# A change to a kernel

A Trainium2 kernel in raw Bass. Each change is traced through the code before it is run; then its result is given, and at the end why.

## The inputs

From the reference program:

~~~python
kernel_name = 'mk_adaln_d1_jaxref_r4_3edea1'
~~~

The reference program's inputs, by name, type and shape:

~~~text
L0_attn_x: float32 [8, 1024, 256]
L0_attn_Wq: float32 [256, 256]
L0_attn_bq: float32 [256]
L0_attn_Wk: float32 [256, 256]
L0_attn_bk: float32 [256]
L0_attn_Wv: float32 [256, 256]
L0_attn_bv: float32 [256]
L0_attn_Wp: float32 [256, 256]
L0_attn_bp: float32 [256]
L0_ffn_wqkv: float32 [2, 256, 1536]
L0_ffn_q_scale: float32 [2, 64]
L0_ffn_k_scale: float32 [2, 64]
L0_ffn_wo: float32 [2, 512, 256]
L0_ffn_ln_g: float32 [2, 256]
L0_ffn_ln_b: float32 [2, 256]
L0_ffn_w1: float32 [2, 256, 1364]
L0_ffn_b1: float32 [2, 1364]
L0_ffn_w2: float32 [2, 682, 256]
L0_ffn_b2: float32 [2, 256]
L0_c: float32 [8, 256]
L0_wmod: float32 [256, 1536]
~~~

## The kernel

This version passes the check below. Parts that the changes do not touch are left out, as marked.

~~~python
from contextlib import ExitStack
import numpy as np
import concourse.bass as bass
from concourse import mybir
F32 = mybir.dt.float32
F32R = mybir.dt.float32r
BF16 = mybir.dt.bfloat16
I32 = mybir.dt.int32
ALU = mybir.AluOpType
ACT = mybir.ActivationFunctionType
AX = mybir.AxisListType
P = 128
B, T, C = 8, 1024, 256
# ... lines 14 to 16 left out
LN_EPS = 1e-5
# ... lines 18 to 44 left out
    def __init__(self, sems, nc, name, per, by=1):
        self.sem, self.per, self.by, self.seen = sems.enter_context(nc.semaphore(name)), per, by, 0
        sems.signals.append(self)
    def at(self, i, n):
        return i * (self.per * self.by) + ((self.per + n) * self.by + 1)
    def before(self, i, n):
        return self.at(i, n - self.per)
class Chain(Signal):
    def start(self, eng, i):
        self.eng, self.i, self.seen = eng, i, 0
    def step(self, ins):
        self.seen += 1
        ins.then_inc(self.sem, 1)
        self.eng.wait_ge(self.sem, self.at(self.i, self.seen))
    def end(self):
        assert self.seen == self.per, (self.seen, self.per)
# ... lines 61 to 64 left out
def newton_rsqrt(eng, chain, y, v, tmp):
    chain.step(eng.tensor_tensor(tmp, y, y, ALU.mult))
    chain.step(eng.scalar_tensor_tensor(out=tmp, in0=tmp, scalar=-0.5, in1=v, op0=ALU.mult, op1=ALU.mult))
    return eng.scalar_tensor_tensor(out=y, in0=tmp, scalar=1.5, in1=y, op0=ALU.add, op1=ALU.mult)
def modulation_stage(nc, sems, c_in, wmod, mod_dram):
    with ExitStack() as ctx:
        sb = lambda name, shape, dt=F32: ctx.enter_context(nc.sbuf_tensor(name, shape, dt))
# ... lines 72 to 169 left out
    start, rate, _ = PASS1_AT[g]
# ... lines 171 to 173 left out
def attention_stage(nc, sems, x_in, w_in, b_in, mod_dram, x1_dram, f_dram, parts_dram, max_dram, turns):
    with ExitStack() as ctx:
        sb = lambda name, shape, dt=F32: ctx.enter_context(nc.sbuf_tensor(name, shape, dt))
        ps = lambda name, shape, dt=F32: ctx.enter_context(nc.psum_tensor(name, shape, dt))
        sig = lambda name, per, by=1: Signal(sems, nc, name, per, by)
        plain = lambda name: sems.enter_context(nc.semaphore(name))
# ... lines 180 to 195 left out
        aggr = sb("a_aggr", [P, TB, 2])
        rstd = sb("a_rstd", [P, TB])
        var = sb("a_var", [P, TB])
        var_tmp = sb("a_var_tmp", [P, TB])
        h_hi = sb("a_h_hi", [P, CK, T], F32R)
        h_lo = sb("a_h_lo", [P, CK, T], F32R)
        qk = sb("a_qk", [P, 2 * CK, T])
# ... lines 203 to 217 left out
        ring = [ps(f"a_ring{n}", [P, 1024]) for n in range(2)]
# ... lines 219 to 221 left out
        NR, NU, NPREP = len(RING_FILLS), LAST * NUNIT, len(PREP_FILLS)
        NT = len(TERMS_Q)
        w_loaded = plain("a_w_loaded")
        const_made = plain("a_const_made")
        hi_split = plain("a_w_hi_split")
# ... lines 227 to 266 left out
        NORM_STEPS, MAXIMA_STEPS = 14, 5
        lead_steps = Chain(sems, nc, "a_lead_steps", NORM_STEPS + MAXIMA_STEPS)
        dve_steps = Chain(sems, nc, "a_dve_steps", 2 * NORM_STEPS + G1 * MAXIMA_STEPS + 2 * G1)
        pool_steps = Chain(sems, nc, "a_pool_steps", 2)
# ... lines 271 to 673 left out
                def take_values(p):
                    slot, full, read, k = ring_slot(("v", p))
                    dve.wait_ge(full.sem, full.at(ahead, k + 1))
                    for t in range(4):
                        ins = dve.tensor_tensor(v_t[:, 4 * p + t, :, 0:D1],
                                                slot[:, t * C:(t + 1) * C].rearrange("p (h d) -> p h d", d=D1),
                                                b_v[:, :].rearrange("p (h d) -> p h d", d=D1), ALU.add)
                    ins.then_inc(read.sem, 1)
# ... lines 682 to 796 left out
H2, D2, WIN = 8, 64, 128
NWIN = T // WIN
PAIRS = H2 // 2
NPP = NWIN * PAIRS
INNER = H2 * D2
HID = C * 4 * 2 // 3
HK = -(-HID // P)
HPAD = HK * P
HLAST = HID - (HK - 1) * P
QK_SCALE = 8.0
NORM_MIN = 1e-12
UNIT = 2
UT = UNIT * WIN
NU = NWIN // UNIT
# ... lines 811 to 815 left out
K_RING = 3
# ... lines 817 to 820 left out
def key_slots(w):
    slots = [u % K_RING for _, u in key_blocks(w)]
# ... lines 823 to 828 stand in the diff
    freqs = np.arange(T, dtype=f)[:, None] * (f(1.0) / f(10000.0) ** (half / f(D2)))[None, :]
    base = (half + f(0.4 * D2)) / f(1.4 * D2)
    scale = base[None, :] ** ((np.arange(T, dtype=f) - f(T // 2)) / f(WIN // 2))[:, None]
    two = lambda a, b: np.concatenate([a, b], axis=1).astype(f)
    cos, sin, scale = two(np.cos(freqs), np.cos(freqs)), two(-np.sin(freqs), np.sin(freqs)), two(scale, scale)
    return np.stack([cos * scale, sin * scale, cos / scale, sin / scale]).astype(f)
def plan_mlp():
    plan = {}
    put = lambda step, *piece: plan.setdefault(step, []).append(piece)
    for u, s in ((-1, FIRST), (0, 13), (1, 21), (2, 29)):
        put(s, "moments", u, None)
        put(s + 1, "norm", u, None)
        put(s + 2, "hT", u, None)
# ... lines 842 to 872 stand in the diff
            slots["ot"].append(("oT", (pp - MEET_LAG) // PAIRS))
        if 0 <= pp - OUT_LAG < NPP and (pp - OUT_LAG) % PAIRS == PAIRS - 1:
            slots["t"].append(("wo", (pp - OUT_LAG) // PAIRS))
    return slots
# ... lines 877 to 882 stand in the diff
        sb = lambda name, shape, dt=F32: ctx.enter_context(nc.sbuf_tensor(f"{pre}_{name}", shape, dt))
        ps = lambda name, shape, dt=F32: ctx.enter_context(nc.psum_tensor(f"{pre}_{name}", shape, dt))
        sig = lambda name, per, by=1: Signal(sems, nc, f"{pre}_{name}", per, by)
        plain = lambda name: sems.enter_context(nc.semaphore(f"{pre}_{name}"))
# ... lines 887 to 891 left out
        tab = sb("tab", [P, 2, 2, NWIN, D2])
        qk_scale = sb("qk_scale", [P, 2, D2])
        ln_g = sb("ln_g", [P, CK])
# ... lines 895 to 902 left out
# ... lines 903 to 911 stand in the diff
        var_log = sb("var_log", [P, UNIT])
        inv = sb("inv", [P, NWIN, 2 * H2])
        inv_tmp = sb("inv_tmp", [P, 2 * H2])
        scale_q = sb("scale_q", [P, NWIN, H2])
# ... lines 916 to 924 left out
        stats = sb("stats", [P, UNIT, 2, 6])
        aggr = sb("aggr", [P, UNIT, 2])
# ... lines 927 to 932 stand in the diff
        ag = sb("ag", [P, HK, 2, UT])
        hid_p = part("hid", [P, HK, UT])
        flat = lambda x, names: x.rearrange(f"p {names} -> p ({names})")
# ... lines 936 to 938 left out
        read = {n: sig(f"read_{n}", len(fills)) for n, fills in FILLS.items()}
        const_made = plain("const_made")
        stage_zero = plain("stage_zero")
        raw_loaded = [plain(f"raw_loaded{n}") for n in range(7)]
        hi_split = plain("hi_split")
# ... lines 944 to 947 left out
# ... lines 948 to 960 stand in the diff
# ... lines 961 to 964 left out
        pairs_met = sig("pairs_met", NPP)
# ... lines 966 to 974 left out
        hid_lo = sig("hid_lo", 2 * NU)
        b2_added = sig("b2_added", NU)
# ... lines 977 to 983 stand in the diff
# ... lines 984 to 992 left out
        sample_before = lambda i, closing: turns - 1 if closing or turns == 1 else (i + (turns - 1)) % turns
        blocks_of = lambda u: slice(UNIT * (u % NU), UNIT * (u % NU) + UNIT)
# ... lines 995 to 1001 stand in the diff
        pieces += [(w1_raw[n], w1_p[0][:, n, :, :], w1_p[1][:, n, :, :]) for n in range(CK)]
# ... lines 1003 to 1005 left out
# ... lines 1006 to 1012 stand in the diff
# ... lines 1013 to 1036 left out
                                 .rearrange("(p m) -> p m", m=1)).then_inc(small_loaded, 16)
# ... lines 1038 to 1043 stand in the diff
                for pp in range(FIRST, STEPS):
# ... lines 1045 to 1055 left out
                              .then_inc(f_loaded[u // 2].sem, 16)
# ... lines 1057 to 1063 stand in the diff
                            sp.wait_ge(read[name].sem, read[name].at(i, n + 1))
                        sp.dma_start(rows_of(f_out, before if u < 0 else i, u), fr[:, blocks_of(u), :])\
                          .then_inc(f_stored[u % NU].sem, 16)
# ... lines 1067 to 1078 left out
        def _(pool):
            for raw in w1_raw:
                pool.memset(raw[:, :, HID:HPAD], 0.0).then_inc(stage_zero, 1)
            pool.memset(fr[:, TB - UNIT:TB, :], 0.0).then_inc(stage_zero, 1)
            pool.memset(hs[:, :, :], 0.0).then_inc(stage_zero, 1)
            pool.memset(b1_c[:, :, :], 0.0).then_inc(stage_zero, 1)
            pool.memset(ident[:, :], 0.0).then_inc(const_made, 1)
            pool.memset(mask[:, :, :], 0.0).then_inc(const_made, 1)
            for t in turned:
# ... lines 1088 to 1094 stand in the diff
            pool.affine_select(out=m[:, 0:4:3, :], in_=m[:, 0:4:3, :], compare_op=ALU.is_ge, fill=MASKED,
                               base=0, pattern=[[0, 2], [1, WIN]], channel_multiplier=-1).then_inc(const_made, 1)
            pool.affine_select(out=m[:, 1:3, :], in_=m[:, 1:3, :], compare_op=ALU.is_ge,
                               fill=MASKED, base=0, pattern=[[0, 2], [-1, WIN]], channel_multiplier=1)\
                .then_inc(const_made, 1)
# ... lines 1100 to 1106 left out
            pool.wait_ge(lo_split, TAIL_PIECE + 1)
# ... lines 1108 to 1121 stand in the diff
                def share_out(pp):
                    lo = WIN if pp < PAIRS else 0
                    pool.wait_ge(share_done.sem, share_done.at(i, pp + 1))
                    weights = e[:, pp % E_RING, :, lo:]
# ... lines 1126 to 1132 stand in the diff
                        pool.wait_ge(normed.sem, normed.at(i, u + 2))
# ... lines 1134 to 1136 left out
                    elif piece == "product":
                        for half in range(2):
                            ms = slice(HK // 2 * half, HK // 2 * (half + 1))
                            pool.wait_ge(hid_hi.sem, hid_hi.at(i, 2 * (u + 1) + half + 1))
# ... lines 1141 to 1147 stand in the diff
                        pool.wait_ge(x1_loaded.sem, x1_loaded.at(i, u + 2))
# ... lines 1149 to 1152 left out
                        pool.tensor_tensor(rows, rows, x1_l[:, :, :], ALU.add).then_inc(finished.sem, 1)
                for pp in range(FIRST, STEPS):
# ... lines 1155 to 1166 stand in the diff
            for n, (raw, hi, lo) in enumerate(pieces):
                act.wait_ge(raw_loaded[n], 16 * n_loads[n])
                act.activation(hi, raw, ACT.Copy).then_inc(hi_split, 1)
# ... lines 1170 to 1193 stand in the diff
                    act.activation(q_p[0][:, w % 2, :, :].rearrange("p a t -> p (a t)"), src[:, :], ACT.Copy)\
                       .then_inc(q_hi.sem, 1)
                def take_k(w):
# ... lines 1197 to 1209 stand in the diff
                    for hh in range(2):
# ... lines 1211 to 1213 left out
                        ins = act.activation(weights, weights, ACT.Exp, scale=-1.0, bias=bias[:, pp, hh:hh + 1],
                                             accum_out=total[:, pp, hh:hh + 1])
                    ins.then_inc(exp_done.sem, 1)
                def inverse_root(done, k, seeded, out, src, log):
                    act.wait_ge(done.sem, done.at(i, k))
                    act_steps.step(act.activation(log, src, ACT.Ln))
                    act.activation(out, log, ACT.Exp, scale=-0.5).then_inc(seeded.sem, 1)
# ... lines 1221 to 1227 left out
                def piece_of_mlp(piece, u, m):
# ... lines 1229 to 1242 left out
                    elif piece == "product":
                        for half in range(2):
                            ms = slice(HK // 2 * half, HK // 2 * (half + 1))
                            act.wait_ge(multiplied.sem, multiplied.at(i, 2 * (u + 1) + half + 1))
                            act.activation(hid_p[0][:, ms, :], ag[:, ms, 0, :], ACT.Copy).then_inc(hid_hi.sem, 1)
                for pp in range(FIRST, STEPS):
                    if not closing:
                        if pp in (FIRST, F_LATER):
                            half = int(pp == F_LATER)
                            for c in range(CK):
# ... lines 1253 to 1279 stand in the diff
                    act_steps.end()
            def take_turned(eng, i, pp):
                name, n, k = FILL_AT[("et", pp)]
                eng.wait_ge(full[name].sem, full[name].at(i, k + 1))
                if pp >= 2:
                    eng.wait_ge(pairs_met.sem, pairs_met.at(i, pp - 1))
                lo = 1 if pp < PAIRS else 0
                dst = e_t[:, pp % 2, :, :].rearrange("p (h b) t -> p h b t", h=2)[:, :, lo:, :]
                src = bank[name][:, :].rearrange("p (h b t) -> p h b t", h=2, b=2)[:, :, lo:, :]
                eng.activation(dst, src, ACT.Copy).then_inc(read[name].sem, 1)
            loop(act, body)
        @block.tensor
        def _(pe):
# ... lines 1293 to 1300 stand in the diff
                    name, n, _ = FILL_AT[what]
# ... lines 1302 to 1314 left out
                def project(what, w):
                    if what == "q" and w % 4 == 0:
                        read_of(("fT", w // 4, 0))
                        read_of(("fT", w // 4, 1))
                    slot, done = fill((what, w))
                    at = INNER * "qkv".index(what)
                    for c in range(CK):
                        tok = slice(w * WIN + 1 - c, (w + 1) * WIN + 1 - c)
                        mm = three(slot[:, :], lambda a: turned[a][:, c, tok], lambda b: wqkv_p[b][:, c, at:at + INNER],
                                   c == 0, c == CK - 1)
                    mm.then_inc(done, 1)
                def turn_qk(what, w):
                    a = int(what == "kT")
                    if a:
                        pe.wait_ge(rotated.sem, rotated.at(i, w + 1))
                    else:
                        pe.wait_ge(summed_parts.sem, summed_parts.at(i, 2 * w + 1))
                    slot, done = fill((what, w))
                    for p in range(PAIRS):
                        mm = pe.transpose(slot[:, p * P:(p + 1) * P],
                                          qk_rot[:, a, 2 * p:2 * p + 2, :].rearrange("p h d -> p (h d)"),
                                          ident[:, :])
                    mm.then_inc(done, 1)
# ... lines 1338 to 1406 left out
                for pp in range(FIRST, STEPS):
# ... lines 1408 to 1429 stand in the diff
                        piece_of_mlp(*x)
            loop(pe, body)
        @block.vector
        def _(dve):
            for n, (raw, hi, lo) in enumerate(pieces):
# ... lines 1435 to 1480 stand in the diff
                    w, p = pp // PAIRS, pp % PAIRS
                    lo = WIN if w == 0 else 0
                    for hh in range(2):
                        name, _, _ = FILL_AT[("s", pp, hh)]
                        src, back = bank[name], read[name].sem
# ... lines 1486 to 1489 left out
                def query_lo(w):
                    src, back = wait_full(("qT", w))
                    dve.wait_ge(q_hi.sem, q_hi.at(i, w + 1))
                    hi, lo = (x[:, w % 2, :, :].rearrange("p a t -> p (a t)") for x in q_p)
                    dve.tensor_tensor(lo, src[:, :], hi.bitcast(F32), ALU.subtract).then_inc(back, 1)
                def key_lo(w):
                    src, back = wait_full(("kT", w))
                    dve.wait_ge(k_hi.sem, k_hi.at(i, w + 1))
                    hi, lo = (x[:, :, w % K_RING, :] for x in k_p)
                    dve.tensor_tensor(lo, src[:, :].rearrange("p (a t) -> p a t", a=PAIRS), hi.bitcast(F32),
                                      ALU.subtract).then_inc(back, 1)
# ... lines 1501 to 1520 left out
                    dve.tensor_tensor(o_p[1][:, :, :].rearrange("p a t -> p (a t)"), bank["ot"][:, :],
                                      o_p[0][:, :, :].rearrange("p a t -> p (a t)").bitcast(F32), ALU.subtract)\
                        .then_inc(read["ot"].sem, 1)
# ... lines 1524 to 1528 left out
                def moments(u):
# ... lines 1530 to 1533 left out
                    dve.wait_ge(shifted.sem, count(shifted, min(2 * (w + UNIT), 2 * NWIN - 1)))
                    for t in range(UNIT):
# ... lines 1536 to 1550 stand in the diff
                                                    ALU.subtract, ALU.mult)
                    ins.then_inc(normed.sem, 1)
                def piece_of_mlp(piece, u, m):
# ... lines 1554 to 1557 left out
                    elif piece == "hT":
# ... lines 1559 to 1563 left out
                        dve.sem_inc(back, 1)
                    elif piece == "ag":
                        if m == 0:
                            dve.wait_ge(hid_lo.sem, hid_lo.at(i, 2 * (u + 1)))
                        src, back = wait_full((piece, u, m))
                        dve.wait_ge(gelu_done.sem, gelu_done.at(i, HK * (u + 1) + m + 1))
# ... lines 1570 to 1576 stand in the diff
                        src, back = wait_full((piece, u, m))
                        dve.wait_ge(b2_added.sem, b2_added.at(i, u + 2))
                        rows = fr[:, blocks_of(u), :].rearrange("p t c -> p (t c)")
                        dve.tensor_tensor(rows, src[:, :], rows, ALU.add).then_inc(back, 1)
                def activated(pp, lo, hi):
                    for x in pieces_at(pp, closing):
                        if x[0] == "ag" and lo <= x[2] < hi:
                            piece_of_mlp(*x)
# ... lines 1585 to 1588 left out
                for pp in range(FIRST, STEPS):
                    if not closing:
# ... lines 1591 to 1594 left out
# ... lines 1595 to 1625 stand in the diff
# ... lines 1626 to 1631 left out
DEPTH = 2
def stage(nc, program, *args):
    with ExitStack() as ctx:
        sems = Semaphores(nc, ctx)
        program(nc, sems, *args)
        clear(nc, sems.all)
def build(nc, ins, tables, out, turns=B):
# ... lines 1639 to 1650 left out
        final = layer == DEPTH - 1
# ... lines 1652 to 1658 left out
    arrays, ins = {}, {}
    for name in _INS:
        arrays[f"in_{name}"] = np.ascontiguousarray(inputs[name])
        ins[name] = nc.dram_tensor(f"in_{name}", arrays[f"in_{name}"].shape, F32, kind="ExternalInput").ap()
# ... lines 1663 to 1668 left out
~~~

## The check

Each version is built for the chip and then run in the instruction-level simulator with its race detector on. The run must end, and the outputs must be finite and agree with the reference within bounds. A version can fail by a data race, a semaphore race, a deadlock, NaN or inf, wrong values, a read of memory that it has not written, or a refusal by the build. The simulator fills memory that was never written with NaN and refuses most reads of bytes that still belong to an earlier tile.

## Change 1, to the kernel above

~~~diff
--- before.py
+++ after.py
@@ -823,6 +823,7 @@
     return slice(slots[0], slots[-1] + 1, max(slots[-1] - slots[0], 1))
 STEPS = NPP + OUT_LAG
 F_LATER = FIRST + 3
+CONSTS = (3.0, -QK_SCALE / 4, LN_EPS)
 def rotary_tables():
     f = np.float32
     half = np.arange(0, D2, 2, dtype=f)
@@ -842,31 +843,38 @@
         for m in range(HK):
             put(s + 3, "ag", u, m)
         put(s + 4, "product", u, None)
-        put(s + 5 + int(u < 0), "w2", u, None)
+        put(s + 6, "w2", u, None)
     assert max(plan) < STEPS and sum(len(x) for x in plan.values()) == NU * (5 + HK)
     return plan
 MLP_AT = plan_mlp()
+PROJECTED_AT = (("q", -6), ("k", -5), ("v", 1))
+TURNED_AT = (("qT", -3), ("kT", -2))
+def window_at(pp, step):
+    w, p = divmod(pp - step, PAIRS)
+    return w if p == 0 and 0 <= w < NWIN else None
 def plan_fills():
-    slots = {name: [] for name in ("p", "t", "s0", "s1", "et", "ot", "m0", "m1")}
-    n_m = 0
+    slots = {name: [] for name in ("t", "s0", "s1", "et", "ot", "r0", "r1", "r2")}
+    n_r = 0
+    def ring(fill):
+        nonlocal n_r
+        slots[f"r{n_r % 3}"].append(fill)
+        n_r += 1
     for pp in range(FIRST, STEPS):
         if pp in (FIRST, F_LATER):
             slots["et"].append(("fT", int(pp == F_LATER), 0))
             slots["ot"].append(("fT", int(pp == F_LATER), 1))
-        for what, step in (("q", -6), ("k", -5), ("v", 0)):
+        for what, step in PROJECTED_AT:
             if (pp - step) % PAIRS == 0 and 0 <= (pp - step) // PAIRS < NWIN:
-                slots["p"].append((what, (pp - step) // PAIRS))
-        if pp % PAIRS == PAIRS - 1 and 0 <= (pp + 1) // PAIRS < NWIN:
-            slots["t"].append(("kT", (pp + 1) // PAIRS))
-        if pp % PAIRS == 2 and 0 <= (pp + 2) // PAIRS < NWIN:
-            slots["t"].append(("qT", (pp + 2) // PAIRS))
+                ring((what, (pp - step) // PAIRS))
+        for what, step in TURNED_AT:
+            if (pp - step) % PAIRS == 0 and 0 <= (pp - step) // PAIRS < NWIN:
+                slots["t"].append((what, (pp - step) // PAIRS))
         if 0 <= pp < NPP:
             for hh in range(2):
                 slots[f"s{hh}"].append(("s", pp, hh))
         for piece, u, m in sorted(MLP_AT.get(pp, ()), key=lambda x: x[0] == "hT"):
             if piece in ("ag", "w2", "hT"):
-                slots[f"m{n_m % 2}"].append((piece, u, m))
-                n_m += 1
+                ring((piece, u, m))
         if 0 <= pp - TURN_LAG < NPP:
             slots["et"].append(("et", pp - TURN_LAG))
         if 0 <= pp - MEET_LAG < NPP and (pp - MEET_LAG) % PAIRS == 0:
@@ -877,6 +885,8 @@
 FILLS = plan_fills()
 FILL_AT = {f: (name, n, sum(1 for x in fills[:n] if x[0] != "oT"))
            for name, fills in FILLS.items() for n, f in enumerate(fills)}
+CLOSING_AT = {f: (name, n, n) for name, fills in FILLS.items()
+              for n, f in enumerate([f for f in fills if f[0] in ("hT", "ag", "w2") and f[1] < 0])}
 def layer_stage(nc, sems, pre, f_in, f_out, tables, wqkv, qs, ks, wo, lg, lb, w1, b1, w2, b2, mod_dram, x1_dram, turns,
                 final):
     with ExitStack() as ctx:
@@ -903,9 +913,8 @@
         x1_l = sb("x1_l", [P, UNIT, C]) if final else None
         hs = sb("hs", [P, TB, P])
         turned = part("turned", [P, CK, T + 2])
-        qk = sb("qk", [P, 2, H2, D2])
+        sq = sb("sq", [P, 2, H2, D2])
         rot = sb("rot", [P, 2, H2, D2])
-        sq = rot[:, :, :, :].rearrange("p a h d -> p (a h) d")
         qk_rot = sb("qk_rot", [P, 2, H2, D2])
         sums = sb("sums", [P, NWIN, 2 * H2])
         logs = sb("logs", [P, 2 * H2])
@@ -927,6 +936,9 @@
         var = sb("var", [P, UNIT])
         var_tmp = sb("var_tmp", [P, UNIT])
         rstd = sb("rstd", [P, UNIT])
+        spare = sb("spare", [P, 1])
+        consts = sb("consts", [P, len(CONSTS), 2 * H2])
+        const = lambda value, n: consts[:, CONSTS.index(value), 0:n]
         hn = sb("hn", [P, UNIT, C])
         h_scaled = sb("h_scaled", [P, CK, UT])
         h_t = part("h_t", [P, CK, UT])
@@ -948,13 +960,16 @@
         gate_loaded = sig("gate_loaded", 1, 16)
         x1_loaded = sig("x1_loaded", NU, 16)
         f_hi = sig("f_hi", 4)
-        squared = sig("squared", NWIN)
+        squared = sig("squared", 2 * NWIN)
         summed = sig("summed", NWIN)
-        inv_done = sig("inv_done", NWIN)
+        sums_seen = sig("sums_seen", NWIN)
+        clipped = sig("clipped", NWIN)
         inv_seeded = sig("inv_seeded", NWIN)
+        scale_done = sig("scale_done", NWIN)
+        aggr_done = sig("aggr_done", NU)
         var_done = sig("var_done", NU)
         rstd_seeded = sig("rstd_seeded", NU)
-        turned_parts = sig("turned_parts", NWIN)
+        rstd_done = sig("rstd_done", NU)
         summed_parts = sig("summed_parts", 2 * NWIN)
         rotated = sig("rotated", NWIN)
         exp_done = sig("exp_done", NPP)
@@ -977,7 +992,8 @@
         gated = sig("gated", NU)
         finished = sig("finished", NU)
         f_stored = [sig(f"f_stored{u}", 1, 16) for u in range(NU)]
-        dve_steps = Chain(sems, nc, f"{pre}_dve_steps", 5 * NU + 4 * NWIN)
+        dve_steps = Chain(sems, nc, f"{pre}_dve_steps", NU)
+        pool_steps = Chain(sems, nc, f"{pre}_pool_steps", 3 * NU + 4 * NWIN)
         act_steps = Chain(sems, nc, f"{pre}_act_steps", NU + NWIN)
         prime(nc, sems.signals)
         block = ctx.enter_context(nc.Block())
@@ -995,7 +1011,7 @@
         rows_of = lambda dram, i, u: dram[i, UT * (u % NU):UT * (u % NU + 1), :].rearrange("(t p) c -> p t c", p=P)
         w1_raw = [x[:, 0:2 * HPAD].rearrange("p (a n) -> p a n", a=2) for x in (fr_flat, ag_flat)]
         wqkv_raw = [flat(e[:, :, :, :], "n h s")[:, 0:3 * INNER], flat(v[:, :, :, :], "w h d")]
-        wo_raw = flat(qk[:, :, :, :], "a h d").rearrange("p (k c) -> p k c", c=C)
+        wo_raw = flat(rot[:, :, :, :], "a h d").rearrange("p (k c) -> p k c", c=C)
         w2_raw = ag_flat[:, 2 * HPAD:2 * HPAD + (HK - 1) * C].rearrange("p (k c) -> p k c", c=C)
         w2_tail = flat(hs[:, 0:2, :], "t c")
         pieces = [(wqkv_raw[n], wqkv_p[0][:, n, :], wqkv_p[1][:, n, :]) for n in range(CK)]
@@ -1006,7 +1022,7 @@
         W1_PIECE, TAIL_PIECE = CK, 2 * CK
         n_loads = [2 if W1_PIECE <= n < TAIL_PIECE else 1 for n in range(len(pieces))]
         NSMALL = 4 + 2 + 2 + 4 + 1
-        n_const = 8 + int(final)
+        n_const = 8 + len(CONSTS) + int(final)
         @block.sync
         def _(sp):
             for n in range(CK):
@@ -1038,6 +1054,7 @@
             sp.dma_start(b2_r[:, 0, :], b2.partition_broadcast(P)).then_inc(small_loaded, 16)
             def body(i, closing=False):
                 before = sample_before(i, closing)
+                spot = CLOSING_AT if closing else FILL_AT
                 if final:
                     sp.wait_ge(finished.sem, finished.before(i, NU))
                     sp.dma_start(x1_l[:, :, :], rows_of(x1_dram, before, -1)).then_inc(x1_loaded.sem, 16)
@@ -1057,7 +1074,7 @@
                     for piece, u, m in pieces_at(pp, closing):
                         if piece != "w2":
                             continue
-                        name, n, _ = FILL_AT[(piece, u, m)]
+                        name, n, _ = spot[(piece, u, m)]
                         if final:
                             sp.wait_ge(finished.sem, finished.at(i, u + 2))
                         else:
@@ -1088,7 +1105,9 @@
                 pool.memset(t[:, :, 0:1].bitcast(F32), 0.0).then_inc(const_made, 1)
             if final:
                 pool.memset(gate_r[:, :, :], 0.0).then_inc(const_made, 1)
-            pool.wait_ge(const_made, 4 + int(final))
+            for n, value in enumerate(CONSTS):
+                pool.memset(consts[:, n, :], value).then_inc(const_made, 1)
+            pool.wait_ge(const_made, 4 + len(CONSTS) + int(final))
             pool.affine_select(out=ident[:, :], in_=ident[:, :], compare_op=ALU.not_equal, fill=1.0, base=0,
                                pattern=[[-1, P]], channel_multiplier=1).then_inc(const_made, 1)
             m = mask[:, :, :].rearrange("p a (b n) -> p (a b) n", b=2)
@@ -1108,14 +1127,32 @@
             pool.memset(hs[0:1, 0, :], 0.0).then_inc(const_made, 1)
             pool.wait_ge(const_made, n_const)
             def body(i, closing=False):
-                def rotate(w):
-                    pool.wait_ge(turned_parts.sem, turned_parts.at(i, w + 1))
-                    for a in range(2):
-                        pool.tensor_tensor(qk_rot[:, a, :, :], qk_rot[:, a, :, :], rot[:, a, :, :], ALU.add)\
-                            .then_inc(summed_parts.sem, 1)
+                spot = CLOSING_AT if closing else FILL_AT
+                pool_steps.start(pool, i)
+                step = pool_steps.step
+                def rotate(what, w):
+                    name, n, _ = FILL_AT[(what, w)]
+                    pool.wait_ge(read[name].sem, read[name].at(i, n + 1))
+                    a = int(what == "k")
+                    pool.tensor_tensor(qk_rot[:, a, :, :], qk_rot[:, a, :, :], rot[:, a, :, :], ALU.add)\
+                        .then_inc(summed_parts.sem, 1)
+                def clip_sums(w):
+                    pool.wait_ge(summed.sem, summed.at(i, w + 1))
+                    pool.sem_inc(sums_seen.sem, 1)
+                    pool.tensor_scalar(sums[:, w, :], sums[:, w, :], NORM_MIN ** 2, None, ALU.max)\
+                        .then_inc(clipped.sem, 1)
+                def newton(y, v, tmp):
+                    step(pool.tensor_tensor(tmp, y, y, ALU.mult))
+                    step(pool.tensor_tensor(tmp, tmp, v, ALU.mult))
+                    step(pool.tensor_tensor(tmp, const(3.0, tmp.shape[-1]), tmp, ALU.subtract))
+                    return pool.tensor_tensor(y, y, tmp, ALU.mult)
+                def inverse_norms(w):
+                    pool.wait_ge(inv_seeded.sem, inv_seeded.at(i, w + 1))
+                    step(newton(inv[:, w, :], sums[:, w, :], inv_tmp[:, :]))
+                    pool.tensor_tensor(scale_q[:, w, :], inv[:, w, 0:H2], const(-QK_SCALE / 4, H2), ALU.mult)\
+                        .then_inc(scale_done.sem, 1)
                 def scale_k(w):
                     pool.wait_ge(summed_parts.sem, summed_parts.at(i, 2 * w + 2))
-                    pool.wait_ge(inv_done.sem, inv_done.at(i, w + 1))
                     pool.tensor_tensor(qk_rot[:, 1, :, :], qk_rot[:, 1, :, :],
                                        inv[:, w, H2:2 * H2].unsqueeze(2).broadcast_to([P, H2, D2]), ALU.mult)\
                         .then_inc(rotated.sem, 1)
@@ -1126,7 +1163,14 @@
                     pool.tensor_tensor(weights, weights, share[:, pp, :].unsqueeze(2)
                                        .broadcast_to([P, 2, 2 * WIN - lo]), ALU.mult).then_inc(e_done.sem, 1)
                 def piece_of_mlp(piece, u, m):
-                    if piece == "hT":
+                    if piece == "moments":
+                        pool.wait_ge(aggr_done.sem, aggr_done.at(i, u + 2))
+                        pool.tensor_tensor(var[:, :], aggr[:, :, 1], const(LN_EPS, UNIT), ALU.add)\
+                            .then_inc(var_done.sem, 1)
+                    elif piece == "norm":
+                        pool.wait_ge(rstd_seeded.sem, rstd_seeded.at(i, u + 2))
+                        newton(rstd[:, :], var[:, :], var_tmp[:, :]).then_inc(rstd_done.sem, 1)
+                    elif piece == "hT":
                         pool.wait_ge(h_hi.sem, h_hi.at(i, u + 2))
                         pool.tensor_tensor(h_t[1][:, :, :], h_scaled[:, :, :], h_t[0][:, :, :].bitcast(F32),
                                            ALU.subtract).then_inc(h_lo.sem, 1)
@@ -1141,7 +1185,7 @@
                             pool.tensor_tensor(hid_p[1][:, ms, :], ag[:, ms, 0, :], hid_p[0][:, ms, :].bitcast(F32),
                                                ALU.subtract).then_inc(hid_lo.sem, 1)
                     elif piece == "w2" and final:
-                        name, n, _ = FILL_AT[(piece, u, m)]
+                        name, n, _ = spot[(piece, u, m)]
                         pool.wait_ge(read[name].sem, read[name].at(i, n + 1))
                         if u >= 0:
                             pool.wait_ge(gate_loaded.sem, gate_loaded.at(i, 1))
@@ -1155,12 +1199,19 @@
                     if not closing:
                         if 0 <= pp - 1 < NPP:
                             share_out(pp - 1)
-                        if pp % PAIRS == 1 and (pp + 3) // PAIRS < NWIN:
-                            rotate((pp + 3) // PAIRS)
-                        if pp % PAIRS == 2 and 0 <= (pp + 2) // PAIRS < NWIN:
-                            scale_k((pp + 2) // PAIRS)
+                        w = window_at(pp, -4)
+                        if w is not None:
+                            rotate("q", w)
+                            clip_sums(w)
+                        w = window_at(pp, -3)
+                        if w is not None:
+                            rotate("k", w)
+                            inverse_norms(w)
+                            scale_k(w)
                     for x in pieces_at(pp, closing):
                         piece_of_mlp(*x)
+                if not closing:
+                    pool_steps.end()
             loop(pool, body)
         @block.scalar
         def _(act):
@@ -1170,24 +1221,21 @@
             act.wait_ge(const_made, n_const - 1)
             act.wait_ge(lo_split, len(pieces))
             act.wait_ge(small_loaded, 16 * NSMALL)
+            act.mul(ln_g[:, :], ln_g[:, :], 0.5).then_inc(hi_split, 1)
+            act.wait_ge(hi_split, len(pieces) + 1)
             act.preload_act_table_set("natural_log_exp_and_others")
             def body(i, closing=False):
+                spot = CLOSING_AT if closing else FILL_AT
                 act_steps.start(act, i)
                 def wait_full(what):
-                    name, n, k = FILL_AT[what]
+                    name, n, k = spot[what]
                     act.wait_ge(full[name].sem, full[name].at(i, k + 1))
                     return bank[name], read[name].sem
-                def take_projected(what, w):
-                    src, back = wait_full((what, w))
-                    if what == "v":
-                        if w >= 3:
-                            act.wait_ge(pairs_met.sem, pairs_met.at(i, PAIRS * (w - 1)))
-                        act.activation(v[:, w % 3, :, :].rearrange("p h d -> p (h d)"), src[:, :], ACT.Copy)\
-                            .then_inc(back, 1)
-                        return
-                    if w and what == "q":
-                        act.wait_ge(turned_parts.sem, turned_parts.at(i, w))
-                    act.activation(qk[:, int(what == "k"), :, :].rearrange("p h d -> p (h d)"), src[:, :], ACT.Copy)\
+                def take_values(w):
+                    src, back = wait_full(("v", w))
+                    if w >= 3:
+                        act.wait_ge(pairs_met.sem, pairs_met.at(i, PAIRS * (w - 1)))
+                    act.activation(v[:, w % 3, :, :].rearrange("p h d -> p (h d)"), src[:, :], ACT.Copy)\
                         .then_inc(back, 1)
                 def take_q(w):
                     src, _ = wait_full(("qT", w))
@@ -1197,13 +1245,11 @@
                     src, _ = wait_full(("kT", w))
                     act.activation(k_p[0][:, :, w % K_RING, :], src[:, :].rearrange("p (a t) -> p a t", a=PAIRS),
                                    ACT.Copy).then_inc(k_hi.sem, 1)
-                def square(w):
-                    _, n, _ = FILL_AT[("k", w)]
-                    act.wait_ge(read["p"].sem, read["p"].at(i, n + 1))
+                def square(what, w):
+                    src, _ = wait_full((what, w))
                     if w:
-                        act.wait_ge(summed_parts.sem, summed_parts.at(i, 2 * w))
-                    act.activation(sq.rearrange("p h d -> p (h d)"),
-                                   qk[:, :, :, :].rearrange("p a h d -> p (a h d)"), ACT.Square)\
+                        act.wait_ge(summed.sem, summed.at(i, w))
+                    act.activation(sq[:, int(what == "k"), :, :].rearrange("p h d -> p (h d)"), src[:, :], ACT.Square)\
                         .then_inc(squared.sem, 1)
                 def exponentials(pp):
                     lo = WIN if pp < PAIRS else 0
@@ -1253,27 +1299,25 @@
                                 src, _ = wait_full(("fT", half, c))
                                 act.activation(turned[0][:, c, 1 + 512 * half:513 + 512 * half], src[:, :], ACT.Copy)\
                                     .then_inc(f_hi.sem, 1)
-                        if pp % PAIRS == 2 and (pp + 6) // PAIRS < NWIN:
-                            take_projected("q", (pp + 6) // PAIRS)
-                        if pp % PAIRS == 3 and (pp + 5) // PAIRS < NWIN:
-                            take_projected("k", (pp + 5) // PAIRS)
-                        if pp % PAIRS == 0 and 0 <= pp < NPP:
-                            take_projected("v", pp // PAIRS)
-                        if pp % PAIRS == 2 and 0 <= (pp + 2) // PAIRS < NWIN:
-                            take_q((pp + 2) // PAIRS)
+                        for what, at in PROJECTED_AT:
+                            w = window_at(pp, at)
+                            if w is not None and what == "v":
+                                take_values(w)
+                            elif w is not None:
+                                square(what, w)
                         if 0 <= pp < NPP:
                             exponentials(pp)
                         if 0 <= pp - TURN_LAG < NPP and pp % 4 != 3:
                             take_turned(act, i, pp - TURN_LAG)
-                        if pp % PAIRS == 0 and (pp + 4) // PAIRS < NWIN:
-                            w = (pp + 4) // PAIRS
-                            inverse_root(summed, w + 1, inv_seeded, inv[:, w, :], sums[:, w, :], logs[:, :])
                         if 0 <= pp - MEET_LAG < NPP and (pp - MEET_LAG) % PAIRS == PAIRS - 1:
                             values_hi((pp - MEET_LAG) // PAIRS)
-                        if pp % PAIRS == 3 and 0 <= (pp + 1) // PAIRS < NWIN:
-                            take_k((pp + 1) // PAIRS)
-                        if pp % PAIRS == 3 and (pp + 5) // PAIRS < NWIN:
-                            square((pp + 5) // PAIRS)
+                        if window_at(pp, -3) is not None:
+                            take_q(window_at(pp, -3))
+                        if window_at(pp, -2) is not None:
+                            take_k(window_at(pp, -2))
+                        w = window_at(pp, -4)
+                        if w is not None:
+                            inverse_root(clipped, w + 1, inv_seeded, inv[:, w, :], sums[:, w, :], logs[:, :])
                     for x in pieces_at(pp, closing):
                         piece_of_mlp(*x)
                 if not closing:
@@ -1293,8 +1337,9 @@
             pe.wait_ge(const_made, n_const - 1)
             pe.wait_ge(lo_split, len(pieces))
             def body(i, closing=False):
+                spot = CLOSING_AT if closing else FILL_AT
                 def fill(what):
-                    name, n, _ = FILL_AT[what]
+                    name, n, _ = spot[what]
                     pe.wait_ge(read[name].sem, read[name].at(i, n))
                     return bank[name], full[name].sem
                 def read_of(what):
@@ -1408,22 +1453,18 @@
                     if not closing:
                         if pp in (FIRST, F_LATER):
                             turn_f(int(pp == F_LATER))
-                        if pp % PAIRS == 2 and (pp + 6) // PAIRS < NWIN:
-                            project("q", (pp + 6) // PAIRS)
-                        if pp % PAIRS == 3 and (pp + 5) // PAIRS < NWIN:
-                            project("k", (pp + 5) // PAIRS)
-                        if pp % PAIRS == 0 and 0 <= pp < NPP:
-                            project("v", pp // PAIRS)
+                        for what, at in PROJECTED_AT:
+                            if window_at(pp, at) is not None:
+                                project(what, window_at(pp, at))
                         if 0 <= pp < NPP:
                             scores(pp)
-                        if pp % PAIRS == 2 and 0 <= (pp + 2) // PAIRS < NWIN:
-                            turn_qk("qT", (pp + 2) // PAIRS)
                         if 0 <= pp - TURN_LAG < NPP:
                             turn_weights(pp - TURN_LAG)
                         if 0 <= pp - MEET_LAG < NPP:
                             meet_values(pp - MEET_LAG)
-                        if pp % PAIRS == 3 and 0 <= (pp + 1) // PAIRS < NWIN:
-                            turn_qk("kT", (pp + 1) // PAIRS)
+                        for what, at in TURNED_AT:
+                            if window_at(pp, at) is not None:
+                                turn_qk(what, window_at(pp, at))
                         if 0 <= pp - OUT_LAG < NPP and (pp - OUT_LAG) % PAIRS == PAIRS - 1:
                             project_out((pp - OUT_LAG) // PAIRS)
                     for x in sorted(pieces_at(pp, closing), key=lambda x: x[0] == "hT"):
@@ -1435,46 +1476,43 @@
                 dve.wait_ge(hi_split, n + 1)
                 dve.tensor_tensor(lo, raw, hi.bitcast(F32), ALU.subtract).then_inc(lo_split, 1)
             dve.wait_ge(small_loaded, 16 * NSMALL)
+            dve.wait_ge(hi_split, len(pieces) + 1)
             dve.wait_ge(tab_made, 4)
             dve.wait_ge(const_made, n_const)
             def body(i, closing=False):
+                spot = CLOSING_AT if closing else FILL_AT
                 dve_steps.start(dve, i)
                 step = dve_steps.step
                 def wait_full(what):
-                    name, n, k = FILL_AT[what]
+                    name, n, k = spot[what]
                     dve.wait_ge(full[name].sem, full[name].at(i, k + 1))
                     return bank[name], read[name].sem
                 def sum_squares(w):
-                    dve.wait_ge(squared.sem, squared.at(i, w + 1))
-                    step(dve.reduce_sum(sums[:, w, :], sq, AX.X))
-                    dve.tensor_scalar(sums[:, w, :], sums[:, w, :], NORM_MIN ** 2, None, ALU.max)\
+                    dve.wait_ge(squared.sem, squared.at(i, 2 * w + 2))
+                    dve.reduce_sum(sums[:, w, :], sq[:, :, :, :].rearrange("p a h d -> p (a h) d"), AX.X)\
                        .then_inc(summed.sem, 1)
-                def rotation_products(w, beside):
-                    _, n, _ = FILL_AT[("k", w)]
-                    dve.wait_ge(read["p"].sem, read["p"].at(i, n + 1))
-                    name, _, k = FILL_AT[("kT", w - 1)] if w else FILL_AT[("fT", 0, 1)]
+                def rotation_products(what, w, beside=lambda n: None):
+                    a = int(what == "k")
+                    src, back = wait_full((what, w))
+                    dve.wait_ge(squared.sem, squared.at(i, 2 * w + a + 1))
+                    name, _, k = FILL_AT[(what + "T", w - 1)] if w else FILL_AT[("fT", 0, 1)]
                     dve.wait_ge(full[name].sem, full[name].at(i, k + 1))
-                    cos = tab[:, :, 0, w, :].unsqueeze(2).broadcast_to([P, 2, H2, D2])
-                    dve.tensor_tensor(qk_rot[:, :, :, :], qk[:, :, :, :], cos, ALU.mult)
+                    x = src[:, :].rearrange("p (h d) -> p h d", h=H2)
+                    cos = tab[:, a, 0, w, :].unsqueeze(1).broadcast_to([P, H2, D2])
+                    dve.tensor_tensor(qk_rot[:, a, :, :], x, cos, ALU.mult)
                     beside(0)
-                    for a in range(2):
-                        x = qk[:, a, :, :].rearrange("p h (r d) -> p h r d", r=2)[:, :, ::-1, :]
-                        sin = tab[:, a, 1, w, :].rearrange("p (r d) -> p r d", r=2).unsqueeze(1)\
-                            .broadcast_to([P, H2, 2, D2 // 2])
-                        ins = dve.tensor_tensor(rot[:, a, :, :].rearrange("p h (r d) -> p h r d", r=2), x, sin,
-                                                ALU.mult)
-                        if a:
-                            ins.then_inc(turned_parts.sem, 1)
-                        beside(1 + a)
-                def inverse_norms(w):
-                    dve.wait_ge(inv_seeded.sem, inv_seeded.at(i, w + 1))
-                    newton_rsqrt(dve, dve_steps, inv[:, w, :], sums[:, w, :], inv_tmp[:, :]).then_inc(inv_done.sem, 1)
-                    dve.wait_ge(inv_done.sem, inv_done.at(i, w + 1))
-                    step(dve.tensor_scalar(scale_q[:, w, :], inv[:, w, 0:H2], -QK_SCALE, None, ALU.mult))
+                    x = src[:, :].rearrange("p (h r d) -> p h r d", h=H2, r=2)[:, :, ::-1, :]
+                    sin = tab[:, a, 1, w, :].rearrange("p (r d) -> p r d", r=2).unsqueeze(1)\
+                        .broadcast_to([P, H2, 2, D2 // 2])
+                    dve.tensor_tensor(rot[:, a, :, :].rearrange("p h (r d) -> p h r d", r=2), x, sin, ALU.mult)\
+                       .then_inc(back, 1)
+                    beside(1)
                 def scores_met(pp):
                     if pp >= E_RING:
                         _, _, k = FILL_AT[("et", pp - E_RING)]
                         dve.wait_ge(full["et"].sem, full["et"].at(i, k + 1))
+                    if pp % PAIRS == 0:
+                        dve.wait_ge(scale_done.sem, scale_done.at(i, pp // PAIRS + 1))
                     for hh in range(2):
                         wait_full(("s", pp, hh))
                 def row_tops(pp):
@@ -1536,15 +1574,13 @@
                         dve.bn_stats(stats[:, t, 0, :], fr[:, w + t, 0:P])
                         ins = dve.bn_stats(stats[:, t, 1, :], hs[:, w + t, :])
                     step(ins)
-                    dve.memset(var_tmp[:, 0:1], 0.0)
+                    dve.memset(spare[:, :], 0.0)
                     for t in range(UNIT):
                         ins = dve.bn_aggr(aggr[:, t, :], stats[:, t, :, :].rearrange("p a s -> p (a s)"))
-                    step(ins)
-                    dve.tensor_scalar(var[:, :], aggr[:, :, 1], LN_EPS, None, ALU.add).then_inc(var_done.sem, 1)
+                    ins.then_inc(aggr_done.sem, 1)
                 def norm(u):
                     w = UNIT * (u % NU)
-                    dve.wait_ge(rstd_seeded.sem, rstd_seeded.at(i, u + 2))
-                    step(newton_rsqrt(dve, dve_steps, rstd[:, :], var[:, :], var_tmp[:, :]))
+                    dve.wait_ge(rstd_done.sem, rstd_done.at(i, u + 2))
                     for t in range(UNIT):
                         for src, cols in ((fr[:, w + t, 0:P], slice(0, P)), (hs[:, w + t, :], slice(P, C))):
                             ins = dve.tensor_scalar(hn[:, t, cols], src, aggr[:, t, 0:1], rstd[:, t:t + 1],
@@ -1570,7 +1606,7 @@
                         dve.scalar_tensor_tensor(out=ag[:, m, 0, :], in0=src[:, 0:UT], scalar=b1_c[:, 0, m:m + 1],
                                                  in1=ag[:, m, 1, :], op0=ALU.add, op1=ALU.mult).then_inc(back, 1)
                         if m % (HK // 2) == HK // 2 - 1:
-                            name, n, _ = FILL_AT[(piece, u, m)]
+                            name, n, _ = spot[(piece, u, m)]
                             dve.wait_ge(read[name].sem, read[name].at(i, n + 1))
                             dve.sem_inc(multiplied.sem, 1)
                     elif piece == "w2":
@@ -1595,31 +1631,34 @@
                         if 0 <= pp - 1 < NPP:
                             shares(pp - 1)
                         if pp == 0:
-                            dve.memset(var_tmp[:, 0:1], 0.0)
+                            dve.memset(spare[:, :], 0.0)
                         if 0 <= pp < NPP:
                             row_tops(pp)
-                        if pp % PAIRS == 2 and 0 <= (pp + 2) // PAIRS < NWIN:
-                            query_lo((pp + 2) // PAIRS)
                     if pp < 0:
                         late_pieces(pp)
                     if closing:
                         activated(pp, 0, 3)
                     else:
-                        if pp % PAIRS == 0 and (pp + 4) // PAIRS < NWIN:
-                            sum_squares((pp + 4) // PAIRS)
-                            rotation_products((pp + 4) // PAIRS, lambda n: activated(pp, n, n + 1))
+                        w = window_at(pp, -5)
+                        if w is not None:
+                            rotation_products("q", w)
+                        w = window_at(pp, -4)
+                        if w is not None:
+                            sum_squares(w)
+                            rotation_products("k", w, lambda n: activated(pp, n, n + 1))
+                            activated(pp, 2, 3)
                         else:
                             activated(pp, 0, 3)
-                        if pp % PAIRS == 1 and (pp + 3) // PAIRS < NWIN:
-                            inverse_norms((pp + 3) // PAIRS)
                     activated(pp, 3, HK)
                     if not closing:
                         if 0 <= pp - TURN_LAG < NPP and pp % 4 == 3:
                             take_turned(pp - TURN_LAG)
                         if 0 <= pp - MEET_LAG < NPP and (pp - MEET_LAG) % PAIRS == PAIRS - 1:
                             values_lo((pp - MEET_LAG) // PAIRS)
-                        if pp % PAIRS == 3 and 0 <= (pp + 1) // PAIRS < NWIN:
-                            key_lo((pp + 1) // PAIRS)
+                        if window_at(pp, -3) is not None:
+                            query_lo(window_at(pp, -3))
+                        if window_at(pp, -2) is not None:
+                            key_lo(window_at(pp, -2))
                         if 0 <= pp - OUT_LAG < NPP and (pp - OUT_LAG) % PAIRS == PAIRS - 1:
                             add_attention((pp - OUT_LAG) // PAIRS)
                     if pp >= 0:
~~~

### Trace

1. Hunks in order.
- `CONSTS`: constants for Pool; `PROJECTED_AT`, `TURNED_AT`: step tables, read through `window_at`. `w2` moves to s+6.
- `plan_fills`: banks p, m0, m1 become the ring r0, r1, r2. v moves to step 1, qT to -3, kT to -2.
- `CLOSING_AT`: ring positions for the closing turn.
- Buffers: `qk` goes, `sq` stands alone, `spare` and `consts` are new, `wo_raw` lies in `rot`.
- Semaphores: `squared` 2*NWIN; new `sums_seen`, `clipped`, `scale_done`, `aggr_done`, `rstd_done`, `pool_steps`; `dve_steps` = NU. `inv_done` and `turned_parts` go.
- SP: `spot`. Pool: const memsets, rotate, clip, Newton, var. ACT: halves `ln_g`, squares from PSUM. PE: new steps. DVE: rotation from PSUM, norms removed.

2. Plan bounds. With NU=4 the largest step is 29+6=35, so `max(plan) < STEPS` needs OUT_LAG of at least 4. Its value is left out. The lags form a chain: shares at pp-1, then turn, meet and output. Nothing printed contradicts 4 or more. The count NU*(5+HK) is unchanged.

3. PSUM count: t, s0, s1, et, ot, r0, r1, r2 is eight names, as before. The fill dictionaries iterate `FILLS`. A q or k fill is 512 fp32, one bank.

4. Does ring order on PE match the plan? In one pp the plan puts the projection first, then the MLP pieces with hT last. PE runs `PROJECTED_AT` and later `sorted(pieces_at(...), key=... "hT")`. On t the plan puts TURNED before wo, and PE calls `turn_qk` before `project_out`. The orders match.

5. First trips, taking FIRST=-6: q0 r0, k0 r1, hT(-1) r2 at -4, ag0..5 on r0 r1 r2 r0 r1 r2 at -3, q1 r0, k1 r1, w2(-1) r2, v0 r0. ag0 needs q0 read (DVE step -5), ag1 needs k0 read (DVE -4), ag2 needs hT read. At -3 PE does qT0 before the ags; DVE does `query_lo` after them, but that is bank t and the next t fill, kT0, is at -2. No cycle.

6. Middle trip, step 16, window 5, unit 0: ring holds q5 (14), k5 and hT0 (15), then ag0..5. ag0 takes q5's bank, read by DVE at 15. On DVE, `sum_squares(5)` precedes `rotation_products("k", 5, ...)`. `beside(0)` waits for gelu of ag0 before the sine product releases k5. Can gelu be blocked? ACT at 16 first runs `inverse_root(clipped, 6)`, which waits on Pool's `clip_sums(5)`, which waits on `summed` from the DVE reduction already issued. Pool's earlier waits are share 15 and q5's read, both done earlier on DVE. So ag0's gelu arrives, the sine product then releases k5, and PE fills ag1 for `beside(1)`. ag2 takes hT0's bank, released by DVE's late piece at 15. Closed.

7. Same-step hazard at -4: ACT waits `clipped` before its hT piece, while DVE does `late_pieces` (hT) before `sum_squares`. If DVE's hT waited for ACT's `h_hi`, this would be a cycle. Those DVE lines are left out. The old ACT waited for `summed` in the same position and old DVE reduced after `late_pieces` too, so a DVE wait on `h_hi` would already have blocked. The new intermediary is Pool, whose hT piece comes after the clip; a cycle would need DVE's hT to wait for something that Pool raises at or after the clip, such as the current unit's `h_lo`. `h_lo` is the Pool subtraction from SBUF `h_scaled`, so releasing the PSUM bank does not call for it.

8. Last trips: ag of u=2 at 32, where `window_at(32,-4)` is 9 and returns None, so `activated(pp,0,3)` runs. w2(2) is at 35. v7 at 29 waits `pairs_met` 24, which is windows 0 to 5; slot 7%3 held window 4, used by windows 4 and 5. Enough.

9. PSUM sharing of a q bank: ACT squares it, then DVE waits `squared.at(i, 2 * w + a + 1)`. ACT squares in the order q0, k0, q1, k1, so the count names the right fill. DVE's second read carries `.then_inc(back, 1)`. PE waits `read` before refilling. The PSUM page raises a collision even for two readers, but the wait separates them.

10. Can different engines' increments on `read[rN]` confuse a wait? ACT releases v; DVE releases the others. Each release needs its `full`, and PE fills only after the previous release, so increments are totally ordered. Pool's `read[name].at(i, n + 1)` can only be met first by the named fill.

11. `qk_rot` and `rot` reuse: DVE waits `full` of qT(w-1) or kT(w-1). Those PE transposes waited for `summed_parts` or `rotated`, so Pool has read `rot`. For w=0 it waits fT(0,1), which PE issues after the preceding turn's transposes; PE completes matmuls in program order.

12. `sq` reuse: ACT waits `summed.at(i, w)`. For w=0 in a later turn, ACT had already waited `clipped` 8, which follows `summed` 8.

13. `sums`, `inv`: DVE reduces, Pool clips after `summed`, ACT takes Ln after `clipped`, Pool Newton waits `inv_seeded`. Each dependent Pool instruction has a `step`, as the GPSIMD page of the Trainium skill asks, since consecutive Pool instructions are no barrier between cores. `step(newton(...))` waits before `scale_q` and before `scale_k` read `inv`. DVE waits `scale_done` at each window's first pair.

14. Chain counts. Pool: norm has 3 steps times 4 units, inverse_norms 3+1 times 8 windows: 12+32 = 3*NU+4*NWIN. DVE: only `step(ins)` after bn_stats, once per unit: NU. `sums_seen` has no printed waiter.

15. Values: y(3 - y²v) is twice the rsqrt. For q and k the factor 4 meets -QK_SCALE/4 = -2, giving -8. For rstd the factor 2 meets `act.mul(ln_g, ..., 0.5)`. ACT waits `small_loaded` first, and both ACT and DVE wait `hi_split` len(pieces)+1 afterwards. Clipping keeps Ln above zero, 1e-24 being a normal fp32.

16. `aggr`, `var`, `rstd`: Pool reads `aggr` after `aggr_done`; DVE's next bn_aggr follows `norm`, which waited `rstd_done`. ACT's next Exp into `rstd` follows a later `var_done`, after DVE's `aggr_done`, issued past the norm reads on a FIFO engine. Ordered.

17. const_made: ident, mask and two turned memsets make 4, plus 3 constants; `n_const` grows by 3 and the mid wait by 3. Pool's constants are all SBUF operands, legal there. DVE's rotation has one PSUM input and one SBUF input, legal.

18. Closing: on r2 the u<0 fills are hT, ag2, ag5, w2, positions 0 to 3; `CLOSING_AT` enumerates them so. PE first waits `read.at(turns, 0)`, met when the last full turn is fully read. SP, Pool, ACT, PE and DVE all take `spot` in the printed MLP lines.

19. `wo_raw` in `rot`: 1024 columns, k=4 by c=256. DVE writes `rot` only in its body, after ACT's split was waited through `hi_split`. `qk` and `sq` are both 4 KiB, so growth is about 200 bytes.

20. Weighing: no certain fault. Residual risks are OUT_LAG in the assertion and DVE's hidden hT lines. The riskiest access is DVE reading the ring bank that ACT has squared, closed by the `squared` wait and the single `back` increment. The forecast is a pass.

Verdict before the run: it passes the check (chance of passing: 77 in 100).

### Result

The version passed the check. It also gave the right result on a Trainium2 chip.

## Why change 1 passed

A near version deadlocked:

~~~text
DeadlockException: Deadlock detected!
simulate(): machine quiescent with 40 timeline(s) still parked — deadlock:
  core 0 I-4813: parked on SemWait { wait: SyncWait { sync_type: semaphore, id: 202, ant_name: Some("b0_read_r2"), wait_mode: sem_ge_imm, wait_value: Some(167), wait_reg: None }, receive_overhead_ns: 0 }
  core 0 I-5394: parked on SemWait { wait: SyncWait { sync_type: semaphore, id: 247, ant_name: Some("b0_hid_hi"), wait_mode: sem_ge_imm, wait_value: Some(74), wait_reg: None }, receive_overhead_ns: 35 }
[cut]
~~~

From that version to this one (the hunks that bear on the fault; 4 others are left out):

~~~diff
--- before.py
+++ after.py
@@ -886,4 +886,6 @@
 FILL_AT = {f: (name, n, sum(1 for x in fills[:n] if x[0] != "oT"))
            for name, fills in FILLS.items() for n, f in enumerate(fills)}
+CLOSING_AT = {f: (name, n, n) for name, fills in FILLS.items()
+              for n, f in enumerate([f for f in fills if f[0] in ("hT", "ag", "w2") and f[1] < 0])}
 def layer_stage(nc, sems, pre, f_in, f_out, tables, wqkv, qs, ks, wo, lg, lb, w1, b1, w2, b2, mod_dram, x1_dram, turns,
                 final):
@@ -1072,5 +1075,5 @@
                         if piece != "w2":
                             continue
-                        name, n, _ = FILL_AT[(piece, u, m)]
+                        name, n, _ = spot[(piece, u, m)]
                         if final:
                             sp.wait_ge(finished.sem, finished.at(i, u + 2))
@@ -1222,7 +1226,8 @@
             act.preload_act_table_set("natural_log_exp_and_others")
             def body(i, closing=False):
+                spot = CLOSING_AT if closing else FILL_AT
                 act_steps.start(act, i)
                 def wait_full(what):
-                    name, n, k = FILL_AT[what]
+                    name, n, k = spot[what]
                     act.wait_ge(full[name].sem, full[name].at(i, k + 1))
                     return bank[name], read[name].sem
@@ -1333,6 +1338,7 @@
             pe.wait_ge(lo_split, len(pieces))
             def body(i, closing=False):
+                spot = CLOSING_AT if closing else FILL_AT
                 def fill(what):
-                    name, n, _ = FILL_AT[what]
+                    name, n, _ = spot[what]
                     pe.wait_ge(read[name].sem, read[name].at(i, n))
                     return bank[name], full[name].sem
@@ -1475,8 +1481,9 @@
             dve.wait_ge(const_made, n_const)
             def body(i, closing=False):
+                spot = CLOSING_AT if closing else FILL_AT
                 dve_steps.start(dve, i)
                 step = dve_steps.step
                 def wait_full(what):
-                    name, n, k = FILL_AT[what]
+                    name, n, k = spot[what]
                     dve.wait_ge(full[name].sem, full[name].at(i, k + 1))
                     return bank[name], read[name].sem
~~~

The place most easily broken is the closing turn. `if not closing:` skips `project`, but `ag` now shares r0 and r1 with q and k. The 56 ring fills give 19, 19 and 18 per bank. In `FILL_AT`, ("ag", -1, 0) sits at position 1 of r0 behind q0, and ("ag", -1, 1) at position 1 of r1 behind k0.

With `FILL_AT` in closing (i = 8), PE's `read[name].at(i, n)` for ag0 asks for 19*9+1+1 = 173, while eight full turns leave `read_r0` at 172. The missing release belongs to a q0 that never runs. `CLOSING_AT` counts only the u<0 MLP fills, so ag0 asks for 172, and `spot` gives ACT and DVE the same numbering for `full`.

The near run fits. `b0_hid_hi` 74 = 8*9+2 is Pool's first closing product (taking 8 per turn), starved because no `ag` arrives. `b0_read_r2` 167 = 18*9+4+1 is the read of the closing `w2`, likely SP's store wait. PE's own wait is cut from the message, so naming it is likely only. The former m0 and m1 held MLP pieces alone, so `FILL_AT` was right there. The rule comes from the code: a position must count the fills that run in that turn.

The trace in hindsight. The forecast was right. Step 18 decided it, seeing that all engines number the closing turn through `spot`. No step's conclusion is false here. Step 13 cites the GPSIMD page too widely, since that page asks for a wait where an instruction reads partitions that a different core wrote, and these elementwise operands all start at partition 0, so each core reads its own; the waits are there all the same. Step 18 took r2 as its example, though, where hT, ag2, ag5 and w2 hold positions 0 to 3 in both maps; the difference is on r0 and r1, where ag0 and ag1 go from 1 to 0, and step 20 did not rank this risk. Step 2 rested on the left-out OUT_LAG, step 5 on taking FIRST as -6, and step 7 on left-out DVE hT lines. The run settles the assertion of step 2 and the cycle doubted in step 7.

To carry over. When fills that a closing turn skips are merged into one bank ring with fills it still runs, recount every bank's positions for that turn, on the banks where a skipped fill comes first.
